# A change to a kernel

A Trainium2 kernel in Tile for eight cores. Each change is traced through the code before it is run; then its result is given, and at the end why.

## The inputs

From the reference program:

~~~python
kernel_name = 'mk_macaron_d1_jaxref_r4_2dcbd9'
~~~

The reference program's inputs, by name, type and shape, before any split over the cores:

~~~text
L0_attn_x: bfloat16 [8, 512, 512]
L0_attn_Wq: bfloat16 [512, 1024]
L0_attn_Wk: bfloat16 [512, 256]
L0_attn_Wv: bfloat16 [512, 128]
L0_attn_Wo: bfloat16 [512, 512]
L0_attn_lq1: bfloat16 [16, 32]
L0_attn_lq2: bfloat16 [16, 32]
L0_attn_lk1: bfloat16 [16, 32]
L0_attn_lk2: bfloat16 [16, 32]
L0_attn_rms_w: bfloat16 [32]
L0_ffn_router_w: bfloat16 [512, 16]
L0_ffn_router_b: bfloat16 [16]
L0_ffn_expert_w: bfloat16 [512, 512]
L0_ffn_expert_b: bfloat16 [512]
~~~

## The kernel

This version passes the check below. Parts that the changes do not touch are left out, as marked.

~~~python
import contextlib
import numpy as np
import ml_dtypes
import concourse.tile as tile
import concourse.bass as bass
from concourse import mybir
from concourse.libnrt import PhysicalAddress, get_dma_mask_from_physical, logical_to_physical_core_id
F32 = mybir.dt.float32
F16 = mybir.dt.float16
BF16 = mybir.dt.bfloat16
I32 = mybir.dt.int32
ALU = mybir.AluOpType
ACTF = mybir.ActivationFunctionType
AX = mybir.AxisListType
# ... lines 15 to 21 left out
def _consts():
    p = np.arange(128)
    ident = np.eye(128, dtype=np.float32)
    sel32 = (p[:, None] % 32 == p[None, :] % 32).astype(np.float32)
    m32 = np.where(np.arange(32)[None, :] > (p[:, None] % 32), NEG, 0.0).astype(np.float32)
    ones = np.ones((128, 128), np.float32)
    mk = np.zeros((128, 4, 128), np.float32)
    for jj in range(4):
        mk[:, jj, :] = np.where(p[None, :] > 32 * jj + (p[:, None] % 32), NEG, 0.0)
    cb = np.concatenate([ident, ones, sel32, m32, mk.reshape(128, 512)], axis=1).astype(ml_dtypes.bfloat16)
    theta = (1.0 / 10000.0 ** (np.arange(0, 64, 2, dtype=np.float32) / 64)).astype(np.float32).reshape(2, 1, 16)
    sign = np.array([-1.0, 1.0], np.float32).reshape(1, 2, 1)
    rope = np.zeros((128, 4, 2, 64), np.float32)
    for t in range(4):
        for q in range(128):
            ang = np.float32(128 * t + q) * np.broadcast_to(theta, (2, 2, 16))
            rope[q, t, 0] = np.cos(ang).reshape(-1)
            rope[q, t, 1] = (np.sin(ang) * sign).reshape(-1)
    rope = rope.reshape(128, 512).astype(np.float16)
# ... lines 41 to 43 left out
    k16 = np.arange(16)
    selr = np.zeros((128, 256), np.float32)
    for r2 in range(2):
        for k in range(16):
            R, e = k // 2, k % 2
            selr[k, r2 * 128:(r2 + 1) * 128] = ((e_ == e) & (part * 2 + r2 == R))
    blk = (e_[:, None] == e_[None, :]).astype(np.float32)
    oht = (thr[:, None] == k16[None, :]).astype(np.float32)
    ohe = (e_[:, None] == np.arange(2)[None, :]).astype(np.float32)
    pick = np.zeros((128, 128), np.float32)
    pick[0, :] = 1
    pick[64, :] = 1
    lamsel = np.zeros((128, 128), np.float32)
    lamoh = np.zeros((128, 4), np.float32)
    for h in range(16):
# ... lines 59 to 65 stand in the diff
    for r in range(7):
        ci[:, r] = thr.astype(np.int64) << (26 - 4 * r)
    return cb, rope, cf, cs, ci, c16
def kernel(tc, ins, outs):
# ... lines 70 to 80 left out
    with contextlib.ExitStack() as es:
        P1 = es.enter_context(tc.sbuf_pool(name="persist", bufs=1))
        W = es.enter_context(tc.sbuf_pool(name="work", bufs=2))
        W4 = es.enter_context(tc.sbuf_pool(name="work4", bufs=4))
        PE_ = es.enter_context(tc.psum_pool(name="pse", bufs=4))
        PD = es.enter_context(tc.psum_pool(name="psd", bufs=2))
        PM = es.enter_context(tc.psum_pool(name="psm", bufs=1))
# ... lines 88 to 98 left out
        nc.scalar.activation(warm[:, 1:2], warm[:, 0:1], ACTF.Exp)
        nc.sync.dma_start(out=cb[:, 128:256], in_=cb_d[:, 128:256])
        cf = P1.tile([128, cf_np.shape[1]], F32, name="cf")
        nc.sync.dma_start(out=cf[:], in_=cf_d[:])
# ... lines 103 to 105 left out
        Wkv = P1.tile([128, 4, 400], BF16, name="Wkv")
        nc.sync.dma_start(out=Wkv[:, :, 384:400], in_=ins["L0_ffn_router_w"].rearrange("(c p) n -> p c n", p=128))
        nc.sync.dma_start(out=Wkv[:, :, 0:256], in_=ins["L0_attn_Wk"].rearrange("(c p) n -> p c n", p=128))
# ... lines 109 to 115 stand in the diff
        nc.sync.dma_start(out=be[:], in_=ins["L0_ffn_expert_b"].rearrange("(o n) -> o n", o=1))
        cs = P1.tile([16, 388], F32, name="cs")
        nc.sync.dma_start(out=cs[:], in_=cs_d[:])
        ci = P1.tile([128, 8], I32, name="ci")
        nc.sync.dma_start(out=ci[:], in_=ci_d[:])
        c16 = P1.tile([128, 144], F16, name="c16")
# ... lines 122 to 124 left out
        for i, nm in enumerate(["lq1", "lk1", "lq2", "lk2"]):
# ... lines 126 to 131 left out
            nc.sync.dma_start(out=rmsw[32 * g:32 * g + 32, :], in_=ins["L0_attn_rms_w"].rearrange("(d o) -> d o", o=1))
        ident = cb[:, 0:128]
        ones = cb[:, 128:256]
# ... lines 135 to 146 stand in the diff
        ident16 = c16[:, 16:144]
        state = {}
        def weight_prep():
            csr_ps = PM.tile([128, 16], F32, name="csr_ps", tag="mm")
            for c in range(4):
                nc.tensor.matmul(csr_ps[:], ones, rw[:, c, :], start=(c == 0), stop=(c == 3))
            rb_ps = PM.tile([128, 16], F32, name="rb_ps", tag="mm")
            nc.tensor.matmul(rb_ps[:], ones[0:1, :], rb[:], start=True, stop=True)
# ... lines 155 to 159 left out
        def attn_prep():
            vt = P1.tile([128, 4, 4, 33], BF16, name="vt")
            nc.gpsimd.memset(vt[:], 1.0)
            kz = P1.tile([128, 4, 2, 512], F16, name="kz")
            nc.gpsimd.memset(kz[:], 0.0)
            state.update(kz=kz, vt=vt)
        def lambda_steps():
# ... lines 167 to 171 left out
            yield
            ls = W.tile([16, 2], F32, name="ls")
            nc.vector.tensor_reduce(out=ls[:], in_=lp[:], axis=AX.X, op=ALU.add)
            le = W.tile([16, 2], F32, name="le")
            nc.scalar.activation(le[:], ls[:], ACTF.Exp)
            yield
# ... lines 178 to 190 left out
        def stats(tag):
# ... lines 192 to 195 left out
            rstd = P1.tile([128, 4], F32, name="rstd" + tag)
# ... lines 197 to 210 left out
        class FFN:
# ... lines 212 to 217 left out
            def pre_steps(self, t, l0):
# ... lines 219 to 227 left out
                nc.scalar.activation(ex[:], l2[:], ACTF.Exp, bias=mx[:], scale=1.0, accum_out=sm[:])
                yield
# ... lines 230 to 233 left out
                nc.tensor.transpose(stp, self.Sx[:, t, :], identf)
                yield
                nc.vector.tensor_copy(self.ST[:, t * 128:(t + 1) * 128], stp)
            def normed(self, t):
                nc.gpsimd.tensor_scalar(out=self.xn[:, t, :], in0=self.x[:, t, :], scalar1=self.mv[:, t, 0:1], scalar2=self.rstd[:, t:t + 1], op0=ALU.subtract, op1=ALU.mult)
            def turned(self, t):
                tr(self.xn[:, t, :], self.xT, t)
            def expert(self, t):
                u = PE_.tile([128, 512], F32, name="u", tag="en")
                for c in range(4):
                    nc.tensor.matmul(u[:], self.xT[:, c, t * 128:(t + 1) * 128], We[:, c, :], start=(c == 0), stop=False)
                nc.tensor.matmul(u[:], ones[0:1, :], be[:], start=False, stop=True)
                nc.scalar.mul(self.y[:, t, :], u[:], 0.5)
            def exchange(self):
                self.recv = P1.tile([16, 512], F32, name="recv" + self.tag, tag="recv")
                with tc.collective(replica_groups=RG, shared_outs=[self.recv[:]], sems=1) as cc:
                    (sem,) = cc.sems
                    inc = cc.remote_dma_broadcast_einops(self.recv[:], self.ST[:], remote_sem=sem, rearrange="R (S e) t -> S (R e) t")
                    cc.wait_inc(sem, inc, acquire=[self.recv[:]])
            def select(self, fill=lambda where: None):
                tag, recv = self.tag, self.recv
                vps = [PE_.tile([128, 512], F32, name="vps%d" % i, tag="en")[:] for i in range(2)]
                for r2 in range(2):
                    nc.tensor.matmul(vps[r2], selr[0:16, r2 * 128:(r2 + 1) * 128], recv[:], start=True, stop=True)
                vals_t = P1.tile([128, 1024], F32, name="vals" + tag, tag="vals")
# ... lines 259 to 264 stand in the diff
                bs_i = P1.tile([128, NR], I32, name="bs_i" + tag)
                nc.vector.memset(lo_i[:, 0:1], 0)
# ... lines 267 to 273 stand in the diff
                    tot = PM.tile([128, 16], F32, name="tot", tag="mm")
                    for e in range(2):
                        pe = slice(64 * e, 64 * e + 64)
                        nc.tensor.matmul(tot[pe, :], cnt[pe, 0:1].broadcast_to([64, 64]), c16[pe, 0:16], start=True, stop=True)
                    if r + 1 < NR:
                        nc.vector.tensor_tensor(out=bs_i[:, r:r + 1], in0=lo_i[:, r:r + 1], in1=ci[:, r + 1:r + 2], op=ALU.bitwise_or)
                    fill(r)
# ... lines 281 to 283 left out
                    nc.vector.tensor_scalar(out=j2[:, 1:16], in0=tot[:, 1:16], scalar1=255.5, scalar2=float(2 ** 23 if big else 2 ** (23 - s)),
                                            op0=ALU.is_ge, op1=ALU.add, accum_out=idx[:])
# ... lines 286 to 291 left out
                nc.vector.tensor_scalar(out=tsel[:], in0=ohe, scalar1=lo_i[:, NR:NR + 1].bitcast(F32), scalar2=None, op0=ALU.mult)
                tps = PM.tile([128, 2], F32, name="tps", tag="mm")
                nc.tensor.matmul(tps[:], pick, tsel[:], start=True, stop=True)
# ... lines 295 to 297 left out
                with tc.collective(replica_groups=RG, shared_outs=[tall[:]], sems=1) as cc:
                    (sem,) = cc.sems
                    inc = cc.remote_dma_broadcast_einops(tall[:], tmine[:], remote_sem=sem, repeat="R p f -> S p R f")
                    cc.wait_inc(sem, inc, acquire=[tall[:]])
                fill("wait")
# ... lines 303 to 312 left out
        st, mv, rstd = f1.st, f1.mv, f1.rstd
        xrT = P1.tile([128, 4, 512], BF16, name="xrT", tag="xrT")
        lg = PM.tile([128, 4, 16], F32, name="lg1", tag="at")
        vxe = P1.tile([128, 4], F32, name="vxe")
        stdx = P1.tile([128, 4], F32, name="stdx")
# ... lines 318 to 332 left out
        def keep_warm(n):
            wps = PD.tile([128, 512], F32, name="wps", tag="dT")
            for i in range(n):
                nc.tensor.matmul(wps[:], ident, x_sb[:, i % 4, :], start=True, stop=True)
        keep_warm(7)
        def b16(ap):
            return ap.unsqueeze(2).broadcast_to([128, 4, 16])
        xn = P1.tile([128, 4, 512], BF16, name="xn1", tag="x1a")
        def norm(eng, t):
            eng.tensor_scalar(out=xn[:, t, :], in0=x_sb[:, t, :], scalar1=mv[:, t, 0:1], scalar2=rstd[:, t:t + 1], op0=ALU.subtract, op1=ALU.mult)
        l1 = W.tile([128, 4, 16], F32, name="l1a")
        nc.vector.tensor_tensor(out=l1[:], in0=csr[:].unsqueeze(1).broadcast_to([128, 4, 16]), in1=b16(mv[:, :, 0]), op=ALU.mult)
        nc.vector.tensor_tensor(out=l1[:], in0=lg[:], in1=l1[:], op=ALU.add)
        nc.vector.tensor_tensor(out=l1[:], in0=l1[:], in1=b16(rstd[:]), op=ALU.mult)
        nc.vector.tensor_tensor(out=l1[:], in0=l1[:], in1=rbb[:].unsqueeze(1).broadcast_to([128, 4, 16]), op=ALU.add)
        mx = W.tile([128, 4], F32, name="mx4")
        nc.vector.tensor_reduce(out=mx[:], in_=l1[:], axis=AX.X, op=ALU.max)
        nc.vector.tensor_tensor(out=l1[:], in0=l1[:], in1=b16(mx[:]), op=ALU.subtract)
        nc.scalar.activation(f1.Sx[:], l1[:], ACTF.Exp)
        lgr = P1.tile([128, 4, 16], F32, name="lgr")
        nc.scalar.copy(lgr[:], lg[:])
        norm(nc.vector, 0)
        sm = W.tile([128, 4], F32, name="sm4")
        nc.vector.tensor_reduce(out=sm[:], in_=f1.Sx[:], axis=AX.X, op=ALU.add)
# ... lines 357 to 359 left out
        for t in range(4):
            nc.tensor.transpose(stp[:, t, :], f1.Sx[:, t, :], identf)
        sv = stp[:].rearrange("e t n -> e (t n)")
        nc.vector.tensor_copy(f1.ST[:, 0:256], sv[:, 0:256])
        nc.scalar.copy(f1.ST[:, 256:512], sv[:, 256:512])
        f1.exchange()
        xnT = P1.tile([128, 4, 512], BF16, name="xnT")
        ycT = P1.tile([128, 4, 512], BF16, name="ycT", tag="xrT")
        AB = P1.tile([128, 2, 4, 1408], F16, name="AB", tag="AB")
        y1 = P1.tile([128, 4, 512], F32, name="y1", tag="y")
        cov = P1.tile([128, 4], F32, name="cov")
        yr = P1.tile([128, 4, 16], F32, name="yr")
        sy = P1.tile([128, 2, 4], F32, name="sy")
        my = P1.tile([128, 4], F32, name="my")
        def tr(src, dst, t):
            tp = PD.tile([128, 4, 128], BF16, name="tpf", tag="dT")
            for c in range(4):
                nc.tensor.transpose(tp[:, c, :], src[:, c * 128:(c + 1) * 128], ident)
            nc.scalar.copy(dst[:, :, t * 128:(t + 1) * 128], tp[:])
        for t in range(1, 4):
            norm(nc.vector, t)
# ... lines 381 to 386 stand in the diff
            T = ycT if part else xnT
            if ci == 0:
                Rs[part, t] = W.tile([128, 20, 64], F16, name="R", bufs=3)
            R = Rs[part, t]
            ps = PE_.tile([128, 512], F32, name="pj", tag="en")
            wn = 400 if ci == 2 else 512
            for c in range(4):
                wt = Wkv[:, c, 0:wn] if ci == 2 else Wq[:, c, 512 * ci:512 * ci + 512]
                nc.tensor.matmul(ps[:, 0:wn], T[:, c, t * 128:(t + 1) * 128], wt, start=(c == 0), stop=(c == 3))
            if ci < 2:
                nc.scalar.copy(R[:, 8 * ci:8 * ci + 8, :].rearrange("p h (a w i) -> p (h a) w i", a=2, w=2),
                               ps[:].rearrange("p (m i w) -> p m w i", i=16, w=2))
            else:
                nc.scalar.mul(R[:, 16:20, :].rearrange("p h (a w i) -> p (h a) w i", a=2, w=2),
                              ps[:, 0:256].rearrange("p (m i w) -> p m w i", i=16, w=2), float(1.0 / np.sqrt(D)))
                nc.scalar.copy(AB[:, part, t, 1280:1408], ps[:, 256:384])
                if part:
                    nc.scalar.copy(yr[:, t, :], ps[:, 384:400])
# ... lines 405 to 410 left out
        def rope1(part, t):
            T1 = W.tile([128, 20, 64], F16, name="T1", bufs=3)
            T2 = W.tile([128, 20, 64], F16, name="T2", bufs=3)
            Ts[part, t] = T1, T2
            nc.vector.tensor_tensor(out=T1[:], in0=Rs[part, t][:], in1=rope[:, t, 0, :].unsqueeze(1).broadcast_to([128, 20, 64]), op=ALU.mult)
        def rope2(part, t):
            R = Rs.pop((part, t))
            T1, T2 = Ts.pop((part, t))
            sin = rope[:, t, 1, :].rearrange("p (a w i) -> p a w i", a=2, w=2)
            for w in range(2):
                nc.vector.tensor_tensor(out=half(T2[:], w), in0=half(R[:], 1 - w), in1=sin[:, :, w, :].unsqueeze(1).broadcast_to([128, 20, 2, 16]), op=ALU.mult)
            eng = nc.vector if (part, t) == (1, 3) else nc.gpsimd
            for a in range(2):
                eng.tensor_tensor(out=AB[:, part, t, 0:1024].rearrange("p (a h g e) -> p a g h e", a=2, h=4, g=4)[:, a], in0=q4(T1[:], a), in1=q4(T2[:], a), op=ALU.add)
            eng.tensor_tensor(out=AB[:, part, t, 1024:1280].rearrange("p (a g e) -> p g a e", a=2, g=4), in0=k4(T1[:]), in1=k4(T2[:]), op=ALU.add)
        def expert1(t):
            u = PD.tile([128, 512], F32, name="u1", tag="dT")
            for c in range(4):
                nc.tensor.matmul(u[:], xnT[:, c, t * 128:(t + 1) * 128], We[:, c, :], start=(c == 0), stop=False)
            nc.tensor.matmul(u[:], ones[0:1, :], be[:], start=False, stop=True)
            nc.scalar.activation(y1[:, t, :], u[:], ACTF.Copy, scale=0.5, accum_out=sy[:, 0, t:t + 1])
            sqj = W.tile([128, 512], BF16, name="sqj")
            nc.scalar.activation(sqj[:], u[:], ACTF.Square, scale=0.5, accum_out=sy[:, 1, t:t + 1])
        def centre(t):
            nc.vector.tensor_scalar(out=my[:, t:t + 1], in0=sy[:, 0, t:t + 1], scalar1=1.0 / 512, scalar2=None, op0=ALU.mult)
# ... lines 436 to 442 stand in the diff
            peq.append((name, need, f, a))
        def V(name, need, f, *a):
            dvq.append((name, need, f, a))
        def pA(t):
            for i in range(3):
                P("A%d%d" % (t, i), None, proj, 0, t, i)
        def pC(t):
            P("c%d" % t, "yc%d" % t, lambda: tr(ycs[t][:], ycT, t))
        def pB(t):
            for i in range(3):
                P("B%d%d" % (t, i), None, proj, 1, t, i)
        def pU(t):
            P("U%d" % t, None, expert1, t)
        def vR(p, t):
            V("R%d%d" % (p, t), "AB"[p] + "%d2" % t, rope1, p, t)
            V("S%d%d" % (p, t), None, rope2, p, t)
        def vA(t):
            vR(0, t)
        def vB(t):
            vR(1, t)
        def vY(t):
# ... lines 464 to 472 stand in the diff
            if need and need not in done:
                return False
            dvq.pop(0)
            f(*a)
            done.add(name)
            return True
        def run_p():
            name, need, f, a = peq[0]
            while need and need not in done:
                if not run_v():
                    raise RuntimeError(name)
            peq.pop(0)
            f(*a)
            done.add(name)
        def lagged(k):
# ... lines 488 to 490 left out
            if need and (need not in done or need in recent[-k:]):
# ... lines 492 to 494 left out
        def beat(npe, ndv, lag=1):
            for _ in range(npe):
                if peq:
                    recent.append(peq[0][0])
                    run_p()
                    if peq and peq[0][0][0] == "c" and peq[0][1] in done:
                        run_p()
            for _ in range(ndv):
                lagged(lag)
        def fill(where):
            if where == "wait":
                while peq:
# ... lines 507 to 521 stand in the diff
        nc.gpsimd.tensor_scalar(out=sqm[:], in0=sy[:, 1, :], scalar1=1.0 / 512, scalar2=None, op0=ALU.mult)
        nc.gpsimd.tensor_tensor(out=vy[:], in0=sqm[:], in1=vy[:], op=ALU.subtract)
        nc.vector.tensor_tensor(out=cov[:], in0=cov[:], in1=stdx[:], op=ALU.mult)
# ... lines 525 to 527 left out
        nc.vector.tensor_tensor(out=al[:, 0, :], in0=al[:, 0, :], in1=cov[:], op=ALU.add)
        nc.vector.tensor_tensor(out=al[:, 0, :], in0=al[:, 0, :], in1=f1.w[:], op=ALU.mult)
        nc.vector.tensor_tensor(out=al[:, 0, :], in0=al[:, 0, :], in1=vxe[:], op=ALU.add)
        nc.gpsimd.tensor_tensor(out=al[:, 0, :], in0=al[:, 0, :], in1=mhalf[:, 0:4], op=ALU.pow)
        nc.vector.tensor_tensor(out=al[:, 1, :], in0=al[:, 0, :], in1=stdx[:], op=ALU.mult)
# ... lines 533 to 563 stand in the diff
        Wor = P1.tile([128, 4, 16], BF16, name="Wor")
        def router_side():
            nb = W.tile([128, 4, 16], F32, name="nb")
            for t in range(4):
                nc.vector.scalar_tensor_tensor(out=nb[:, t, :], in0=csr[:], scalar=my[:, t:t + 1], in1=yr[:, t, :], op0=ALU.mult, op1=ALU.subtract)
            for t in range(4):
                nc.vector.scalar_tensor_tensor(out=nbase[:, t, :], in0=nb[:, t, :], scalar=f1.w[:, t:t + 1], in1=lgr[:, t, :], op0=ALU.mult, op1=ALU.subtract)
            yield
            for h in range(4):
                tp = PM.tile([128, 4, 128], BF16, name="tpw", tag="mm")
                for c in range(4):
                    nc.tensor.transpose(tp[:, c, :], Wo[:, h, 128 * c:128 * c + 128], ident)
                yield
                nc.vector.tensor_copy(WoT[:, h], tp[:])
                yield
            wps = PM.tile([128, 4, 16], F32, name="wor_ps", tag="mm")
            for h in range(4):
                for c in range(4):
                    nc.tensor.matmul(wps[:, h, :], WoT[:, h, c, :], rw[:, c, :], start=(c == 0), stop=(c == 3))
            yield
            nc.vector.tensor_copy(Wor[:], wps[:])
        def residual():
            for t in range(4):
                nc.gpsimd.tensor_scalar(out=x1[:, t, :], in0=y1[:, t, :], scalar1=f1.w[:, t:t + 1], scalar2=None, op0=ALU.mult)
                yield
                nc.gpsimd.tensor_tensor(out=x1[:, t, :], in0=x1[:, t, :], in1=x_sb[:, t, :], op=ALU.add)
                yield
        x2 = P1.tile([128, 4, 512], F32, name="x2", tag="Wq")
        Z2all = P1.tile([128, 16, 4], F32, name="Z2all")
        Zall = P1.tile([128, 16, 4, 2], F32, name="Zall")
        lamc = state["lamc"]
        f2 = FFN("f2")
        J = {}
        atb = PM.tile([128, 512], F32, name="atb", tag="at")
        slots = [0]
        def att_view():
            slots[0] ^= 1
# ... lines 601 to 607 stand in the diff
            if j >= 8:
                o = ((15 - j) % 4) * 4096
                return eeb[:, o:o + 4096].rearrange("p (g a n) -> p g a n", g=4, a=2)
            o = (order_small.index(j) % 4) * 2048
            return ees[:, o:o + 2048].rearrange("p (g a n) -> p g a n", g=4, a=2)
# ... lines 613 to 673 stand in the diff
                    cs = slice(128 * ch, 128 * ch + 128)
                    nc.tensor.matmul(dT[:, i, ch, :], ee[:, g, 0, cs], dg[:, g, :], start=True, stop=False)
# ... lines 676 to 682 stand in the diff
            PT = d["PT%d" % gs[0]]
            if gs[0] == 0:
                d["att"] = att_view()
            for i, g in enumerate(gs):
                for ch in range(nch):
                    nc.tensor.matmul(d["att"][:, g, :], PT[:, i, ch, :], vt[:, ch, g, :], start=(ch == 0), stop=(ch == nch - 1))
        def slow1(j, g):
            n = 32 * (j + 1)
            if g == 0:
                J[j] = dict(nmx=W4.tile([128, 4, 2], F32, name="nmx"), Z=W4.tile([128, 4, 2], F32, name="Z"), ee=[])
            d = J[j]
            if g == 0:
                d["eej"] = ee_view(j)
            ee = d["eej"][:, g]
            tiles = [PE_.tile([128, 512], F32, name="en", tag="en")[:, 0:n] for a in range(2)]
            for a in range(2):
                nc.tensor.matmul(tiles[a], qT[:, a, j, :, :].rearrange("p h q -> p (h q)"), kz[:, g, a, 0:n], start=True, stop=False)
                nc.tensor.matmul(tiles[a][:, n - 32:n], ident, m32, start=False, stop=True)
            for a in range(2):
                nc.vector.tensor_reduce(out=d["nmx"][:, g, a:a + 1], in_=tiles[a], axis=AX.X, op=ALU.max, negate=True)
            for a in range(2):
                nc.scalar.activation(ee[:, a, 0:n], tiles[a], ACTF.Exp, bias=d["nmx"][:, g, a:a + 1], scale=1.0, accum_out=d["Z"][:, g, a:a + 1])
            nc.gpsimd.tensor_tensor(out=ee[:, 0, n - 32:n], in0=ee[:, 0, n - 32:n], in1=m32f, op=ALU.add)
            d["ee"].append(ee)
        def slow_small(j):
            d = J[j]
            Z = d["Z"]
            d["rz"] = rz = W4.tile([128, 4, 2], F32, name="rz")
            nc.vector.reciprocal(rz[:], Z[:])
            d["c"] = c_ = W4.tile([128, 4], F32, name="cc_")
            zl = W4.tile([128, 4], F32, name="zl")
            nc.gpsimd.tensor_tensor(out=zl[:], in0=Z[:, :, 0], in1=lam[:], op=ALU.mult)
            nc.gpsimd.tensor_tensor(out=c_[:], in0=zl[:], in1=rz[:, :, 1], op=ALU.mult)
            d["M"] = W4.tile([128, 4], F32, name="M")
            d["att"] = att_view()
        def slow2(j, g):
            d = J[j]
            n = 32 * (j + 1)
            nch = (n + 127) // 128
            npad = nch * 128
            gi = g % 2
            if gi == 0:
                d["dT"] = PD.tile([128, 2, 4, 128], BF16, name="dT", tag="dT")
                d["PT"] = W.tile([128, 2, 4, 128], BF16, name="PTs", tag="R", bufs=3)
            dT, PT, ee, M, rz = d["dT"], d["PT"], d["ee"][g], d["M"], d["rz"]
            dd = W.tile([128, 512], BF16, name="dd", tag="T1", bufs=3)
            e1c = W.tile([128, 512], BF16, name="e1c", tag="T1", bufs=3)
            (nc.gpsimd if j < 8 else nc.vector).tensor_scalar(out=e1c[:, 0:n], in0=ee[:, 1, 0:n], scalar1=d["c"][:, g:g + 1], scalar2=None, op0=ALU.mult)
            nc.vector.tensor_tensor(out=dd[:, 0:n], in0=ee[:, 0, 0:n], in1=e1c[:, 0:n], op=ALU.subtract)
            nc.vector.tensor_reduce(out=M[:, g:g + 1], in_=dd[:, 0:n], axis=AX.X, op=ALU.max)
            dn = W.tile([128, 512], BF16, name="dn", tag="T2", bufs=3)
            if npad > n:
                nc.gpsimd.memset(dn[:, n:npad], NEG)
            nc.vector.tensor_scalar(out=dn[:, 0:n], in0=dd[:, 0:n], scalar1=M[:, g:g + 1], scalar2=rz[:, g, 0:1], op0=ALU.subtract, op1=ALU.mult)
            for ch in range(nch):
                nc.tensor.transpose(dT[:, gi, ch, :], dn[:, ch * 128:(ch + 1) * 128], ident)
            if gi == 1:
                nc.scalar.activation(PT[:, :, 0:nch, :], dT[:, :, 0:nch, :], ACTF.Exp)
                for k in range(2):
                    gg = g - 1 + k
# ... lines 743 to 777 stand in the diff
            yield
            aTs = W.tile([128, 4, 4, 32], BF16, name="aTs", tag="yc", bufs=4)
            nc.vector.tensor_scalar(out=aTs[:].rearrange("p h j q -> p j h q"), in0=aT[:], scalar1=state["rmsws"][:], scalar2=None, op0=ALU.mult)
            yield
# ... lines 782 to 787 left out
            yield
            l0 = W.tile([128, 16], F32, name="l0")
            nc.vector.tensor_tensor(out=l0[:], in0=lg2, in1=nbase[:, t, :], op=ALU.subtract)
            nc.vector.tensor_tensor(out=x2[:, t, :], in0=op[:], in1=x1[:, t, :], op=ALU.add)
            yield
# ... lines 793 to 843 stand in the diff
        nc.vector.tensor_scalar(out=ok1[:], in0=zf, scalar1=1e-30, scalar2=None, op0=ALU.is_ge)
        okc = W.tile([128, 2], F32, name="okc")
        nc.vector.tensor_scalar(out=zf, in0=zf, scalar1=1e30, scalar2=None, op0=ALU.is_le)
        nc.vector.tensor_tensor(out=ok1[:], in0=ok1[:], in1=zf, op=ALU.mult)
        nc.vector.tensor_reduce(out=okc[:, 0:1], in_=ok1[:], axis=AX.X, op=ALU.add)
        z2v = Z2all[:]
# ... lines 850 to 853 left out
        nc.vector.tensor_reduce(out=okc[:, 1:2], in_=ok2[:, 0], axis=AX.XY, op=ALU.add)
        okp = PM.tile([1, 2], F32, name="okp", tag="mm")
        nc.tensor.matmul(okp[:], onecol, okc[:], start=True, stop=True)
        oks = W.tile([1, 1], F32, name="oks")
        nc.vector.tensor_reduce(out=oks[:], in_=okp[:], axis=AX.X, op=ALU.add)
# ... lines 859 to 861 left out
        with tc.If(badr == 1):
            for j in range(17):
                for g in range(4):
                    if j < 16:
                        slow1(j, g)
# ... lines 867 to 873 stand in the diff
        manual = contextlib.ExitStack()
        manual.enter_context(tc.manual_schedule(engines={ET.PE, ET.Activation, ET.DVE, ET.Pool}))
        f2.exchange()
        f2.y = P1.tile([128, 4, 512], F32, name="yf2", tag="AB")
        f2.x = x2
        f2.xn = P1.tile([128, 4, 512], BF16, name="xn2", tag="x1a")
        f2.xT = P1.tile([128, 4, 512], BF16, name="xnT2", tag="xrT")
# ... lines 881 to 887 stand in the diff
            if r < 4:
                f2.turned(r)
# ... lines 890 to 893 left out
        for t in range(4):
            nc.vector.scalar_tensor_tensor(out=x3[:, t, :], in0=f2.y[:, t, :], scalar=f2.w[:, t:t + 1], in1=x2[:, t, :], op0=ALU.mult, op1=ALU.add)
# ... lines 896 to 914 left out
~~~

## The check

Each version is built for the chip and then run in the instruction-level simulator with its race detector on. The run must end, and the outputs must be finite and agree with the reference within bounds. A version can fail by a data race, a semaphore race, a deadlock, NaN or inf, wrong values, a read of memory that it has not written, or a refusal by the build. The simulator fills memory that was never written with NaN and refuses most reads of bytes that still belong to an earlier tile. Tile gives a tile its slot at its first write; tiles of one tag take their slots in the order in which the code first writes them, while other ready work may be reordered; a deadlock over slots is found when the kernel is built.

## Change 1, to the kernel above

~~~diff
--- before.py
+++ after.py
@@ -59,7 +59,7 @@
         lamsel[h, :] = (p // 32 == h % 4)
         lamoh[h, h // 4] = 1
     m32f = m32
-    cf = np.concatenate([np.full((128, 4), -0.5, np.float32), ident, ohe, pick, m32f, np.ones((128, 1), np.float32)], axis=1).astype(np.float32)
+    cf = np.concatenate([np.full((128, 16), -0.5, np.float32), ident, ohe, pick, m32f, np.ones((128, 1), np.float32)], axis=1).astype(np.float32)
     cs = np.concatenate([selr, lamsel, lamoh], axis=1)[0:16].astype(np.float32)
     c16 = np.concatenate([oht, ident], axis=1).astype(np.float16)
     ci = np.zeros((128, 8), np.int32)
@@ -109,7 +109,7 @@
         nc.sync.dma_start(out=Wkv[:, :, 256:384], in_=ins["L0_attn_Wv"].rearrange("(c p) n -> p c n", p=128))
         rope = P1.tile([128, 4, 2, 64], F16, name="rope")
         nc.sync.dma_start(out=rope[:], in_=rope_d[:].rearrange("p (t s n) -> p t s n", t=4, s=2))
-        We_t = P1.tile([128, 4096], BF16, name="We", tag="We")
+        We_t = P1.tile([128, 2048], BF16, name="We", tag="We")
         We = We_t[:, 0:2048].rearrange("p (c n) -> p c n", c=4)
         nc.sync.dma_start(out=We, in_=ins["L0_ffn_expert_w"].rearrange("(c p) n -> p c n", p=128))
         be = P1.tile([1, 512], BF16, name="be")
@@ -135,12 +135,13 @@
         sel32 = cb[:, 256:384]
         m32 = cb[:, 384:416]
         mk = cb[:, 416:928].rearrange("p (j k) -> p j k", j=4)
-        onecol = cf[:, 294:295]
+        onecol = cf[:, 306:307]
         mhalf = cf[:, 0:4]
-        identf = cf[:, 4:132]
-        ohe = cf[:, 132:134]
-        pick = cf[:, 134:262]
-        m32f = cf[:, 262:294]
+        mhalf16 = cf[:, 0:16]
+        identf = cf[:, 16:144]
+        ohe = cf[:, 144:146]
+        pick = cf[:, 146:274]
+        m32f = cf[:, 274:306]
         selr = cs[:, 0:256]
         lamsel = cs[:, 256:384]
         lamoh = cs[:, 384:388]
@@ -259,6 +260,7 @@
                 nc.vector.tensor_copy(vals_t[:, 0:512], vps[0])
                 nc.scalar.copy(vals_t[:, 512:1024], vps[1])
                 vals = vals_t[:]
+                fill("vps")
                 NR = 6
                 lo_i = P1.tile([128, NR + 1], I32, name="lo_i" + tag)
                 thr_i = P1.tile([128, NR], I32, name="thr_i" + tag)
@@ -267,7 +269,7 @@
                 for r in range(NR):
                     s = 26 - 4 * r
                     th = ci[:, 0:1] if r == 0 else thr_i[:, r:r + 1]
-                    junk = P1.tile([128, 1024], BF16, name="junk")
+                    junk = P1.tile([128, 1024], BF16, name="junk", tag="dgx")
                     cnt = W.tile([128, 1], F16, name="cnt")
                     nc.vector.tensor_scalar(out=junk[:], in0=vals, scalar1=th.bitcast(F32), scalar2=0.0,
                                             op0=ALU.is_ge, op1=ALU.add, accum_out=cnt[:])
@@ -381,6 +383,7 @@
         for t in range(4):
             tr(xn[:, t, :], xnT, t)
         keep_warm(3)
+        nc.gpsimd.tensor_tensor(out=stdx[:], in0=vxe[:], in1=rstd[:], op=ALU.mult)
         attn_prep()
         Rs, Ts, ycs = {}, {}, {}
         def proj(part, t, ci):
@@ -436,7 +439,7 @@
             ycs[t] = W.tile([128, 512], BF16, name="yc", bufs=4)
             nc.vector.tensor_scalar(out=ycs[t][:], in0=y1[:, t, :], scalar1=my[:, t:t + 1], scalar2=None, op0=ALU.subtract)
         def covar(t):
-            cvj = W.tile([128, 512], BF16, name="cvj")
+            cvj = W.tile([128, 512], BF16, name="cvj", tag="sqj")
             nc.vector.tensor_tensor_reduce(out=cvj[:], in0=xn[:, t, :], in1=ycs[t][:], scale=1.0, scalar=0.0, op0=ALU.mult, op1=ALU.add, accum_out=cov[:, t:t + 1])
         peq, dvq, done = [], [], set()
         def P(name, need, f, *a):
@@ -464,9 +467,9 @@
             V("yc%d" % t, "U%d" % t, centre, t)
         def vC(t):
             V("cv%d" % t, "U%d" % t, covar, t)
-        for f, a in ((pA, 0), (pA, 1), (pU, 0), (pU, 1), (pU, 2), (pC, 0), (pU, 3), (pC, 1), (pA, 2), (pC, 2), (pB, 0), (pC, 3), (pA, 3), (pB, 1), (pB, 2), (pB, 3)):
+        for f, a in ((pA, 0), (pA, 1), (pU, 0), (pU, 1), (pA, 2), (pU, 2), (pC, 0), (pC, 1), (pA, 3), (pU, 3), (pB, 0), (pC, 2), (pB, 1), (pC, 3), (pB, 2), (pB, 3)):
             f(a)
-        for f, a in ((vA, 0), (vA, 1), (vY, 0), (vY, 1), (vY, 2), (vY, 3), (vA, 2), (vC, 0), (vB, 0), (vC, 1), (vA, 3), (vC, 2), (vB, 1), (vC, 3), (vB, 2), (vB, 3)):
+        for f, a in ((vA, 0), (vA, 1), (vY, 0), (vY, 1), (vA, 2), (vC, 0), (vY, 2), (vA, 3), (vC, 1), (vY, 3), (vB, 0), (vC, 2), (vB, 1), (vC, 3), (vB, 2), (vB, 3)):
             f(a)
         def run_v():
             name, need, f, a = dvq[0]
@@ -507,15 +510,17 @@
                     beat(1, 1)
                 while dvq:
                     run_v()
+                keep_warm(8)
+            elif where == "vps":
+                beat(3, 1, 1)
             else:
                 next(lams, None)
                 beat(2, 2, 2)
-        while peq[0][0] != "U2":
+        while peq[0][0] != "A20":
             beat(1, 1)
         lams = lambda_steps()
         next(lams)
         f1.select(fill)
-        nc.gpsimd.tensor_tensor(out=stdx[:], in0=vxe[:], in1=rstd[:], op=ALU.mult)
         vy = P1.tile([128, 4], F32, name="vy")
         nc.gpsimd.tensor_tensor(out=vy[:], in0=my[:], in1=my[:], op=ALU.mult)
         sqm = P1.tile([128, 4], F32, name="sqm")
@@ -533,31 +538,53 @@
         nc.vector.tensor_tensor(out=al[:, 2, :], in0=al[:, 0, :], in1=f1.w[:], op=ALU.mult)
         qT = P1.tile([128, 2, 16, 4, 32], F16, name="qT")
         kz, vt, lam = state["kz"], state["vt"], state["lam"]
-        dgx = P1.tile([128, 4, 2, 128], F16, name="dgx")
+        dgx = P1.tile([128, 4, 2, 128], F16, name="dgx", tag="dgx")
         for t in range(4):
             for i in range(2):
                 nc.vector.tensor_scalar(out=dgx[:, t, i, :], in0=ident16, scalar1=al[:, 1 + i, t:t + 1], scalar2=None, op0=ALU.mult)
-        def combine(t):
+        def combine_k(t):
             ps = PE_.tile([128, 2, 128], F32, name="ck", tag="en")
             for a in range(2):
                 for i in range(2):
                     nc.tensor.matmul(ps[:, a, :], AB[:, i, t, 1024 + 128 * a:1152 + 128 * a], dgx[:, t, i, :], start=(i == 0), stop=(i == 1))
             for g in range(4):
                 pg = slice(32 * g, 32 * g + 32)
-                nc.scalar.copy(kz[pg, g, :, 128 * t:128 * t + 128], ps[pg, :, :])
-            for a in range(2):
-                ps = PE_.tile([128, 4, 128], F32, name="cq", tag="en")
-                for h in range(4):
-                    o = 512 * a + 128 * h
-                    for i in range(2):
-                        nc.tensor.matmul(ps[:, h, :], AB[:, i, t, o:o + 128], dgx[:, t, i, :], start=(i == 0), stop=(i == 1))
-                nc.vector.tensor_copy(qT[:, a, 4 * t:4 * t + 4, :, :], ps[:].rearrange("p h (j q) -> p j h q", q=32))
-            ps = PE_.tile([128, 128], F32, name="cv", tag="en")
-            for i in range(2):
-                nc.tensor.matmul(ps[:], dgx[:, t, i, :], AB[:, i, t, 1280:1408], start=(i == 0), stop=(i == 1))
-            nc.scalar.copy(vt[:, t, :, 0:32], ps[:].rearrange("p (g d) -> p g d", g=4))
+                dst = kz[pg, g, :, 128 * t:128 * t + 128]
+                if t % 2:
+                    nc.vector.tensor_copy(dst, ps[pg, :, :])
+                else:
+                    nc.scalar.copy(dst, ps[pg, :, :])
+        def combine_q(t, a, pool, tag):
+            ps = pool.tile([128, 4, 128], F32, name="cq", tag=tag)
+            for h in range(4):
+                o = 512 * a + 128 * h
+                for i in range(2):
+                    nc.tensor.matmul(ps[:, h, :], AB[:, i, t, o:o + 128], dgx[:, t, i, :], start=(i == 0), stop=(i == 1))
+            dst = qT[:, a, 4 * t:4 * t + 4, :, :]
+            src = ps[:].rearrange("p h (j q) -> p j h q", q=32)
+            if a:
+                nc.scalar.copy(dst, src)
+            else:
+                nc.vector.tensor_copy(dst, src)
+        def combine_v():
+            ps = PD.tile([128, 4, 128], F32, name="cv", tag="dT")
+            for t in range(4):
+                for i in range(2):
+                    nc.tensor.matmul(ps[:, t, :], dgx[:, t, i, :], AB[:, i, t, 1280:1408], start=(i == 0), stop=(i == 1))
+            nc.scalar.copy(vt[:, :, :, 0:32], ps[:].rearrange("p t (g d) -> p t g d", g=4))
         for t in range(4):
-            combine(t)
+            combine_k(t)
+        for a in range(2):
+            combine_q(3, a, PE_, "en")
+        def combine_rest():
+            for t in (1, None, 2, 0):
+                if t is None:
+                    combine_v()
+                    yield
+                else:
+                    for a in range(2):
+                        combine_q(t, a, PD, "dT")
+                        yield
         x1 = y1
         nbase = P1.tile([128, 4, 16], F32, name="nbase")
         WoT = P1.tile([128, 4, 4, 128], BF16, name="WoT", tag="xrT")
@@ -601,7 +628,7 @@
             o = 132 * slots[0]
             return atb[:, o:o + 132].rearrange("p (g d) -> p g d", g=4)
         eeb = P1.tile([128, 16384], BF16, name="eeb", tag="big")
-        ees = P1.tile([128, 8192], BF16, name="ees", tag="AB")
+        ees = P1.tile([128, 8192], BF16, name="ees")
         order = [15, 7, 14, 6, 13, 5, 4, 12, 3, 11, 2, 10, 1, 0, 9, 8]
         order_small = [j for j in order if j < 8]
         def ee_view(j):
@@ -613,61 +640,74 @@
         def units(j):
             k = 4 if j < 4 else 2 if j < 8 else 1
             return [list(range(g, g + k)) for g in range(0, 4, k)]
-        def s1(j, gs):
+        def s1a(j, gs):
             n = 32 * (j + 1)
             k = len(gs)
-            g0 = gs[0]
-            if g0 == 0:
+            if gs[0] == 0:
                 J[j] = dict(nmx=W4.tile([128, 4, 2], F32, name="nmxf", bufs=8), ee=ee_view(j))
-            d = J[j]
-            ee = d["ee"]
-            if g0 == 0 and n % 128:
-                nc.gpsimd.memset(ee[:, :, :, n:128 * ((n + 127) // 128)], 0.0)
-            en = []
+                if n % 128:
+                    nc.gpsimd.memset(J[j]["ee"][:, :, :, n:128 * ((n + 127) // 128)], 0.0)
+            d = J[j]
+            d["en%d" % gs[0]] = en = []
             for a in range(2):
                 e = PE_.tile([128, k, 512 // k], F32, name="en", tag="en")
                 for i, g in enumerate(gs):
                     nc.tensor.matmul(e[:, i, 0:n], qT[:, a, j, :, :].rearrange("p h q -> p (h q)"), kz[:, g, a, 0:n], start=True, stop=False)
                     nc.tensor.matmul(e[:, i, n - 32:n], ident, m32, start=False, stop=True)
                 en.append(e)
+        def s1max(j, gs):
+            d = J[j]
+            n = 32 * (j + 1)
+            g0, k = gs[0], len(gs)
             for a, m in ((0, min(n, 64)), (1, n)):
-                nc.vector.tensor_reduce(out=d["nmx"][:, g0:g0 + k, a], in_=en[a][:, :, 0:m], axis=AX.X, op=ALU.max, negate=True)
+                nc.vector.tensor_reduce(out=d["nmx"][:, g0:g0 + k, a], in_=d["en%d" % g0][a][:, :, 0:m], axis=AX.X, op=ALU.max, negate=True)
+                yield
+        def s1b(j, gs):
+            d = J[j]
+            n = 32 * (j + 1)
+            en = d["en%d" % gs[0]]
             for a in range(2):
                 for i, g in enumerate(gs):
-                    nc.scalar.activation(ee[:, g, a, 0:n], en[a][:, i, 0:n], ACTF.Exp, bias=d["nmx"][:, g, a:a + 1], scale=1.0, accum_out=Zall[:, j, g, a:a + 1])
+                    nc.scalar.activation(d["ee"][:, g, a, 0:n], en[a][:, i, 0:n], ACTF.Exp, bias=d["nmx"][:, g, a:a + 1], scale=1.0, accum_out=Zall[:, j, g, a:a + 1])
         def small(j):
             d = J[j]
             ee = d["ee"]
             d["rz"] = rz = W4.tile([128, 4, 2], F32, name="rzf", bufs=8)
             nc.vector.reciprocal(rz[:], Zall[:, j, :, :])
+            yield
             nc.vector.tensor_tensor(out=rz[:], in0=lamc[:], in1=rz[:], op=ALU.mult)
+            es = W.tile([128, 4, 2, 32], F32, name="es")
+            nc.gpsimd.tensor_tensor(out=es[:], in0=ee[:, :, :, 0:32], in1=rz[:].unsqueeze(3).broadcast_to([128, 4, 2, 32]), op=ALU.mult)
+            ds = W.tile([128, 4, 32], F32, name="ds")
+            nc.gpsimd.tensor_tensor(out=ds[:], in0=es[:, :, 0, :], in1=es[:, :, 1, :], op=ALU.add)
+            if j == 0:
+                nc.gpsimd.tensor_tensor(out=ds[:], in0=ds[:], in1=m32f.unsqueeze(1).broadcast_to([128, 4, 32]), op=ALU.add)
             d["dg"] = dg = W4.tile([128, 4, 128], BF16, name="dg")
-            for g in range(4):
-                nc.gpsimd.tensor_scalar(out=dg[:, g, :], in0=ident, scalar1=rz[:, g, 0:1], scalar2=None, op0=ALU.mult)
-            es = W.tile([128, 4, 2, 32], F32, name="es")
-            nc.vector.tensor_tensor(out=es[:], in0=ee[:, :, :, 0:32], in1=rz[:].unsqueeze(3).broadcast_to([128, 4, 2, 32]), op=ALU.mult)
-            ds = W.tile([128, 4, 32], F32, name="ds")
-            nc.vector.tensor_tensor(out=ds[:], in0=es[:, :, 0, :], in1=es[:, :, 1, :], op=ALU.add)
-            if j == 0:
-                nc.vector.tensor_tensor(out=ds[:], in0=ds[:], in1=m32f.unsqueeze(1).broadcast_to([128, 4, 32]), op=ALU.add)
+            nc.gpsimd.tensor_tensor(out=dg[:], in0=ident.unsqueeze(1).broadcast_to([128, 4, 128]), in1=rz[:, :, 0:1].broadcast_to([128, 4, 128]), op=ALU.mult)
+            yield
+            yield "lag"
             d["nM"] = nM = W4.tile([128, 4], F32, name="nMf", bufs=8)
             nc.vector.tensor_reduce(out=nM[:], in_=ds[:], axis=AX.X, op=ALU.max, negate=True)
+            yield
             nc.vector.scalar_tensor_tensor(out=nM[:], in0=rz[:, :, 1], scalar=-1.0, in1=nM[:], op0=ALU.mult, op1=ALU.min)
+            ready.extend((j, u) for u in units(j))
+            yield
         def prep_t(j, gs):
             d = J[j]
             n = 32 * (j + 1)
             npad = 128 * ((n + 127) // 128)
             k = len(gs)
             d["t%d" % gs[0]] = t_ = W4.tile([128, k, 512 // k], BF16, name="t_")
+            wait_s2.append((j, gs))
             for i, g in enumerate(gs):
                 nc.vector.tensor_scalar(out=t_[:, i, 0:npad], in0=d["ee"][:, g, 1, 0:npad], scalar1=d["rz"][:, g, 1:2], scalar2=d["nM"][:, g:g + 1], op0=ALU.mult, op1=ALU.add)
+                yield
         def s2(j, gs):
             d = J[j]
             nch = (j + 4) // 4
             k = len(gs)
             ee, dg, t_ = d["ee"], d["dg"], d["t%d" % gs[0]]
-            dT = PD.tile([128, k, 4 // k, 128], F32, name="dT", tag="dT")
-            d["PT%d" % gs[0]] = PT = W4.tile([128, k, 4 // k, 128], BF16, name="PT")
+            d["dT"] = dT = PD.tile([128, k, 4 // k, 128], F32, name="dT", tag="dT")
             for i, g in enumerate(gs):
                 for ch in range(nch):
                     last = ch == nch - 1
@@ -676,7 +716,12 @@
                     nc.tensor.matmul(dT[:, i, ch, :], t_[:, i, cs], ident, start=False, stop=not last)
                     if last:
                         nc.tensor.matmul(dT[:, i, ch, :], mk[:, j % 4, :], ident, start=False, stop=True)
-            nc.scalar.activation(PT[:, :, 0:nch, :], dT[:, :, 0:nch, :], ACTF.Exp)
+        def s2a(j, gs):
+            d = J[j]
+            nch = (j + 4) // 4
+            k = len(gs)
+            d["PT%d" % gs[0]] = PT = W4.tile([128, k, 4 // k, 128], BF16, name="PT")
+            nc.scalar.activation(PT[:, :, 0:nch, :], d["dT"][:, :, 0:nch, :], ACTF.Exp)
         def s2b(j, gs):
             d = J[j]
             nch = (j + 4) // 4
@@ -743,35 +788,34 @@
                     for ch in range(nch):
                         nc.tensor.matmul(d["att"][:, gg, :], PT[:, k, ch, :], vt[:, ch, gg, :], start=(ch == 0), stop=(ch == nch - 1))
         T = {}
-        def s3(j):
+        def gather_att(j):
             t = j // 4
-            av_t = W4.tile([128, 4, 33], F32, name="av")
-            av = av_t[:]
-            nc.vector.tensor_copy(av, J[j]["att"])
-            nc.gpsimd.tensor_copy(Z2all[:, j, :], av[:, :, 32])
+            if t not in T:
+                T[t] = [W.tile([128, 4, 4, 33], F32, name="av"), 0]
+            T[t][1] += 1
+            nc.vector.tensor_copy(T[t][0][:, j % 4], J[j]["att"])
             del J[j]
-            if t not in T:
-                T[t] = [W.tile([128, 4, 4, 32], BF16, name="an"), 0]
-            T[t][1] += 1
-            done = T[t][1] == 4
-            an = T[t][0]
-            yield
-            sq = W4.tile([128, 4, 32], F32, name="sq")
-            nc.gpsimd.tensor_tensor(out=sq[:], in0=av[:, :, 0:32], in1=av[:, :, 0:32], op=ALU.mult)
-            z2 = W4.tile([128, 4], F32, name="z2")
+            return s3(t) if T[t][1] == 4 else None
+        def s3(t, eng=None):
+            eng = eng or nc.gpsimd
+            av = T.pop(t)[0][:].rearrange("p j g d -> p (j g) d")
+            nc.gpsimd.tensor_copy(Z2all[:, 4 * t:4 * t + 4, :].rearrange("p j g -> p (j g)"), av[:, :, 32])
+            sq = W.tile([128, 16, 32], F32, name="sq", tag="R", bufs=3)
+            eng.tensor_tensor(out=sq[:], in0=av[:, :, 0:32], in1=av[:, :, 0:32], op=ALU.mult)
+            z2 = W.tile([128, 16], F32, name="z2")
             nc.vector.scalar_tensor_tensor(out=z2[:], in0=av[:, :, 32], scalar=1e-8, in1=av[:, :, 32], op0=ALU.mult, op1=ALU.mult)
             yield
-            ss = W4.tile([128, 4], F32, name="ss")
+            yield
+            ss = W.tile([128, 16], F32, name="ss")
             nc.vector.tensor_reduce(out=ss[:], in_=sq[:], axis=AX.X, op=ALU.add)
+            yield
             nc.vector.scalar_tensor_tensor(out=ss[:], in0=ss[:], scalar=1.0 / 32, in1=z2[:], op0=ALU.mult, op1=ALU.add)
-            yield
-            nc.gpsimd.tensor_tensor(out=ss[:], in0=ss[:], in1=mhalf[:, 0:4], op=ALU.pow)
-            yield
-            nc.vector.tensor_tensor(out=an[:, j % 4], in0=av[:, :, 0:32], in1=ss[:].unsqueeze(2).broadcast_to([128, 4, 32]), op=ALU.mult)
-            if not done:
-                return
-            del T[t]
-            yield "heavy"
+            nc.gpsimd.tensor_tensor(out=ss[:], in0=ss[:], in1=mhalf16, op=ALU.pow)
+            yield
+            yield
+            an = W.tile([128, 4, 4, 32], BF16, name="an", tag="sqj")
+            nc.vector.tensor_tensor(out=an[:].rearrange("p j g d -> p (j g) d"), in0=av[:, :, 0:32], in1=ss[:].unsqueeze(2).broadcast_to([128, 16, 32]), op=ALU.mult)
+            yield
             aT = PM.tile([128, 4, 4, 32], BF16, name="aT", tag="mm")
             for jj in range(4):
                 nc.tensor.transpose(aT[:, jj, :, :].rearrange("p h q -> p (h q)"), an[:, jj, :, :].rearrange("p g d -> p (g d)"), ident)
@@ -793,51 +837,58 @@
             f2.sf(t, x2[:, t, :])
             yield
             yield from f2.pre_steps(t, l0[:])
-        wait_small, wait_s2, wait_av, tails, heavy = [], [], [], [], []
-        def slot(k=1):
-            if wait_s2:
-                jg = wait_s2.pop(0)
-                s2(*jg)
-            else:
-                jg = None
-            if wait_av:
-                j, gs = wait_av.pop(0)
-                s2b(j, gs)
-                if gs[-1] == 3:
-                    tails.append(s3(j))
-                    next(tails[-1])
-            if jg:
-                wait_av.append(jg)
-            if wait_small and wait_small[0][1] <= 0:
-                j = wait_small.pop(0)[0]
-                small(j)
-                wait_s2.extend((j, u) for u in units(j))
-            for w in wait_small:
-                w[1] -= 1
-            if wait_s2:
-                prep_t(*wait_s2[0])
-            for tl in list(tails):
-                if tl in heavy:
-                    continue
-                r = next(tl, "end")
-                if r is not None:
-                    tails.remove(tl)
-                if r == "heavy":
-                    heavy.append(tl)
-            for _ in range(max(k, min(len(heavy), 2))):
-                if heavy and next(heavy[0], "end") == "end":
-                    heavy.pop(0)
-        side, side2 = residual(), router_side()
-        for j in order:
-            for u in units(j):
-                s1(j, u)
-                slot()
-                next(side, None)
-                next(side2, None)
-                if u[-1] == 3:
-                    wait_small.append([j, 0])
-        while wait_small or wait_s2 or wait_av or tails or heavy:
-            slot(2)
+        ready, wait_s2, wait_av, smalls, heavy = [], [], [], [], []
+        sides = [combine_rest(), router_side(), residual()]
+        def slot(nxt, cur):
+            s2u = wait_s2.pop(0) if wait_s2 else None
+            if s2u:
+                s2(*s2u)
+            if nxt:
+                s1a(*nxt)
+            if cur:
+                s1b(*cur)
+            if s2u:
+                s2a(*s2u)
+            avu = wait_av.pop(0) if wait_av else None
+            if avu:
+                s2b(*avu)
+            lanes = []
+            if nxt:
+                lanes.append(s1max(*nxt))
+            if avu and avu[1][-1] == 3:
+                h = gather_att(avu[0])
+                if h:
+                    heavy.append(h)
+            lanes += smalls
+            if ready and len(wait_s2) < 2:
+                lanes.append(prep_t(*ready.pop(0)))
+            for sd in list(sides):
+                if next(sd, "end") == "end":
+                    sides.remove(sd)
+            left = 1 if nxt else 3
+            while lanes or (heavy and left):
+                for ln in list(lanes):
+                    r = next(ln, "end")
+                    if r == "end" and ln in smalls:
+                        smalls.remove(ln)
+                    if r is not None:
+                        lanes.remove(ln)
+                if heavy and left:
+                    left -= 1
+                    if next(heavy[0], "end") == "end":
+                        heavy.pop(0)
+            if cur and cur[1][-1] == 3:
+                smalls.append(small(cur[0]))
+            if s2u:
+                wait_av.append(s2u)
+        todo = [(j, u) for j in order for u in units(j)]
+        s1a(*todo[0])
+        for _ in s1max(*todo[0]):
+            pass
+        for i, u in enumerate(todo):
+            slot(todo[i + 1] if i + 1 < len(todo) else None, u)
+        while smalls or ready or wait_s2 or wait_av or heavy:
+            slot(None, None)
         manual.close()
         ok1 = W.tile([128, 128], F32, name="ok1")
         zf = Zall[:].rearrange("p a b c -> p (a b c)")
@@ -867,7 +918,7 @@
                     if j > 0:
                         slow2(j - 1, g)
                 if j > 0:
-                    for _ in s3(j - 1):
+                    for _ in gather_att(j - 1) or ():
                         pass
                 if j < 16:
                     slow_small(j)
@@ -881,7 +932,7 @@
         for t in range(2):
             f2.normed(t)
         def fill2(r):
-            if r == "wait":
+            if r in ("wait", "vps"):
                 return
             if r < 2:
                 f2.normed(r + 2)
~~~

### Trace

1. The diff, hunk by hunk.
 - `cf` gets 16 columns of -0.5 instead of 4, and the slices shift by 12; `mhalf16` is new.
 - `We_t` is halved to 2048 columns.
 - `fill("vps")` is added in `select`; `junk` takes tag "dgx"; `stdx` moves earlier; `cvj` takes tag "sqj".
 - The projection queues are reordered, `keep_warm(8)` is added, and the loop stops at "A20".
 - `combine` splits into `combine_k`, `combine_q`, `combine_v` and the lazy `combine_rest`.
 - `ees` leaves tag "AB".
 - `s1` and `s2` split; `small` and `prep_t` become generators.
 - `gather_att` and a per-block `s3(t)` replace `s3(j)`. `av` moves from `W4` to `W`, `sq` to tag "R", `an` to tag "sqj".
 - `slot` is rewritten with `lanes`, `smalls`, `heavy` and `sides`. The slow path and `fill2` are adapted.

2. `cf` offsets: 16 + 128 = 144, +2 = 146, +128 = 274, +32 = 306, +1 = 307. The slices 16:144, 144:146, 146:274, 274:306 and 306:307 match the concatenation.

3. `We_t`: `We = We_t[:, 0:2048]` uses exactly the new width. For space, `ees` adds 16384 bytes per partition. `We_t` returns 4096, and the junk/dgx, cvj, an and sq merges return 2048 each. The total cannot be formed from the printed lines.

4. Tag "dgx", one slot: `junk` is 1024 x 2 = 2048 bytes, and `dgx` is 4 x 2 x 128 x 2 = 2048. Order in the code: the `junk` tiles of f1, then `dgx`, then its last reader in `combine_rest`, then the `junk` of f2. The lifetimes do not overlap. Tag "sqj" holds scratch until `an`, which comes after all the projections.

5. Does a late `combine_rest` leave `qT` unread or unwritten? The first units are 15 (four), 7 (two), 14 (four). Before the loop, t = 3 is written. Slots 0 and 1 write t = 1, slot 2 writes `vt`, slots 3 and 4 write t = 2, slots 5 and 6 write t = 0. Unit (7,[0,1]) is issued by `s1a` in slot 3, after both halves of t = 1. Block 0 is first used at j = 3, in slot 23. `sides` is not in the final while condition, yet 44 slots exceed the 11 steps of `router_side`.

6. PSUM: `en` has four banks. `s1a(nxt)` takes two while `cur` holds two, and `s1b` of the preceding unit came a slot earlier, so that fits. Each `dT` is read by `s2a` in its own slot. Each `combine_v` group starts after the former group in the bank has finished.

7. Unit timing. A j whose last `cur` is slot s runs the first part of `small` in s+1, up to `yield "lag"`. The second part and `ready.extend` run in s+2, after the test of `ready`. `prep_t` can start in s+3, one unit a slot; `s2` follows one slot later, `s2b` and `gather_att` one more.
 - Last `cur` slots: 15 at 3, 7 at 5, 14 at 9, 6 at 11, 13 at 15, 5 at 17, 4 at 19, 12 at 23, 3 at 24, 11 at 28.
 - `prep_t`: 15 in 6–9, 7 in 10–11, 14 in 12–15, 6 in 16–17, 13 in 18–21, 5 in 22–23, 4 in 24–25, 12 in 26–29, 3 in 30, 11 in 31–34.
 - `gather_att`: 15 in 11, 7 in 13, 14 in 17, 6 in 19, 13 in 23, 5 in 25, 4 in 27, 12 in 31, 3 in 32, 11 in 36.

8. `dg`, four buffers: in slot 20 the live ones belong to 13, 5 and 4; in slot 36, after its `s2`, to 10, 1 and 0. Three at most, so this pool suffices. The `ds` tiles of j = 1 and j = 0 overlap, two in two buffers.

9. Is `av` also deep enough? `T[t] = [W.tile([128, 4, 4, 33], F32, name="av"), 0]` is in `W`, with bufs=2 and no override. It is first written at the first gathered j of block t and last read by the `an` multiply in `s3(t)`. First writes: block 3 in slot 11, block 1 in slot 13, block 0 in slot 32 (j = 3), block 2 in slot 36 (j = 11). With two slots, block 0 needs block 1 or 3 released, and block 2 needs another of them released.

10. When do they release? `left = 1 if nxt else 3` gives one heavy step per slot while units remain, and only `heavy[0]` advances. Block 1 completes with j = 4 in slot 27, and its first step runs then. The steps are: 1 (Z2all, sq, z2), 2 (empty), 3 (reduce), 4 (pow), 5 (empty), 6 (`an`). Step 6 falls in slot 32. In that slot `gather_att` of j = 3 is called before the `while lanes` loop, so VectorE's order has the `av` write of block 0 before the `an` multiply of block 1.

11. Block 3 completes in slot 31, and its generator queues behind block 1. After `an`, block 1 still has at least the `aT` step (7), the `aTs` step (8), the left-out lines ending in a yield (9), and the `l0`/`x2` step (10), with `yield from f2.pre_steps` after. Ten steps from slot 27 reach slot 36, so block 3 takes its first step no earlier than 37 and its `an` no earlier than 42. Blocks 3, 1 and 0 are live at the write in slot 32; even with block 1 gone, blocks 3, 0 and 2 are live at the write in slot 36.

12. Can other ready work overtake the blocked copy? `nc.vector.tensor_copy(T[t][0][:, j % 4], J[j]["att"])` and the `an` multiply are both on VectorE. The loop ends with `manual.close()`, and the later reopening names `ET.DVE` in `manual_schedule`. The opening line for the loop is left out; the close shows that a manual stretch covers it. The name indicates the written order per engine, and the Trainium skill page on PSUM gives VectorE's queue as strict FIFO. The copy then waits for a release whose last reader stands behind it on the same engine.

13. Did the old code have the same exposure? There `av` was per j in `W4`, with four buffers and readers within a few slots. The per-block `an` was last read at the first heavy step, and heavy ran up to two steps a slot. The longer hold at a slower drain is new.

14. Remaining places: `gather_att(j - 1) or ()` works in the slow path, where each `s3` is drained at once. `fill2` returns on "vps".

15. Weighing: the operands, the `cf` offsets and the `qT` order hold. The `av` ring is overcommitted at fixed trips of a static loop, on every run under written order, so a slot deadlock found at the build is the forecast. The uncertainty is the left-out opening of the manual stretch.

Verdict before the run: it deadlocks (chance of passing: 10 in 100).

### Result

The version deadlocked.

~~~text
concourse.bass_interp.DeadlockException: Deadlock detected!
Tile av_2055 (needed by I-2056, InstTensorCopy from kernel.py::796) is waiting for a slot of tag 'av' (without tag= or offset=, a tile's tag is its name) of pool 'work' (bufs=2); all of that tag's slots are held by av_1259, av_1331.
If the tiles on a line above must be live at the same time, raise bufs= for their tag or give some of them another tag.
Core 0, ins I-2057, InstTensorReduce from kernel.py::663 deadlocked waiting for instruction I-2056, InstTensorCopy from kernel.py::796 to start in instruction I-2057
Core 0, ins I-2059, InstTensorScalarPtr from kernel.py::703 deadlocked waiting for instruction I-2057, InstTensorReduce from kernel.py::663 to start in instruction I-2059
Core 0, ins I-2061, InstTensorTensor from kernel.py::817 deadlocked waiting for instruction I-2059, InstTensorScalarPtr from kernel.py::703 to start in instruction I-2061
Core 0, ins I-2062, InstTensorReduce from kernel.py::663 deadlocked waiting for instruction I-2061, InstTensorTensor from kernel.py::817 to start in instruction I-2062
Core 0, ins I-2065, InstMatmult from kernel.py::716 deadlocked waiting for instruction I-2059, InstTensorScalarPtr from kernel.py::703 to complete in instruction I-2065
Core 0, ins I-2066, InstMatmult from kernel.py::715 deadlocked waiting for instruction I-2065, InstMatmult from kernel.py::716 to start in instruction I-2066
Core 0, ins I-2067, InstMatmult from kernel.py::716 deadlocked waiting for instruction I-2059, InstTensorScalarPtr from kernel.py::703 to complete in instruction I-2067
Core 0, ins I-2067, InstMatmult from kernel.py::716 deadlocked waiting for instruction I-2065, InstMatmult from kernel.py::716 to start in instruction I-2067
Core 0, ins I-2067, InstMatmult from kernel.py::716 deadlocked waiting for instruction I-2066, InstMatmult from kernel.py::715 to start in instruction I-2067
Core 0, ins I-2068, InstMatmult from kernel.py::715 deadlocked
~~~

## Trying a fix

Steps 9 to 12 found this. `av_2055` is block 0's tile, `I-2056` the `gather_att` copy of j = 3; `av_1259` and `av_1331` are blocks 3 and 1. The last reader that frees block 1 stands behind the copy on VectorE. Three slots are needed, also at slot 36.

~~~diff
--- before.py
+++ after.py
@@ -792,5 +792,5 @@
             t = j // 4
             if t not in T:
-                T[t] = [W.tile([128, 4, 4, 33], F32, name="av"), 0]
+                T[t] = [W.tile([128, 4, 4, 33], F32, name="av", tag="T2", bufs=3), 0]
             T[t][1] += 1
             nc.vector.tensor_copy(T[t][0][:, j % 4], J[j]["att"])
~~~

Block 1 is freed in slot 32, so blocks 3, 1, 0 and then 3, 0, 2 fit three slots. `av` takes 2112 bytes against 2560 for a `T2` tile, and the projections are done with that tag, so the two old `av` slots are saved. In the slow path one `av` leaves two slots for `dn`, whose readers follow at once. Remaining risks are a left-out use of `T2` and a second fault later in the build or run. Chance of passing: 77 in 100.

The patched version passed the check.

The patched version passes, so three slots of tag `T2` were enough for this build and run, which was not on a chip. The patch cures the fault: block 0's copy gets a slot before block 1 is released. It takes back nothing of the change. Whether `bufs=3` in `av`'s own tag would have fitted the space was not tried. That the projections are the last earlier users of `T2` rests partly on left-out lines.

## Why change 1 failed

The rule, from the message and the slot behaviour of the tile pool: a first write needs a free slot. The release that frees one must not itself wait for that write; here it did, because under the written order it stood behind that write on the same engine. Before the change there was one `av` per j in `W4`, with four slots and readers a few slots later, so no release of an `av` waited for a whole block to be gathered.

On a chip. The build stops while the instructions are being ordered, so no program exists and nothing reaches a chip.

The trace in hindsight. The forecast was right, by the right cause. Steps 9 to 11 decided it, and a recount gives the same slots.

One side remark is false: step 8 says the `ds` tiles of j = 1 and j = 0 overlap. In slot 36 the maximum that reads the `ds` of j = 1 stands in the first round of the lanes, before the `rz` multiply of j = 0 on the same engine, on which the `ds` of j = 0 depends. Two buffers suffice either way, and the verdict does not turn on it.

Step 12 rested on the left-out opening of the manual stretch; the "to start" chain on VectorE settles it. Step 11 also counted one step (9) whose work is left out, though the yield that ends it is printed; that count matters only for slot 36. No run showed the later block 2 clash by itself; the patched version has three slots there too. The open space total of step 3 is still not known as a number; the patched version, which adds no larger tile to `T2`, built.

To carry over. When a per-item tile becomes a per-group tile that is released by a generator drained at a fixed rate, count, at each group's first write, that group and the earlier groups whose last reader stands later in the written order, and compare the largest count with bufs. Here it is three, in slots 32 and 36.
